# A change to a kernel

A Trainium2 kernel in raw Bass. Each change is traced through the code before it is run; then its result is given, and at the end why.

## The inputs

From the reference program:

~~~python
kernel_name = 'mk_cond_seq_d2_seqx_r2_f8a922'
~~~

The reference program's inputs, by name, type and shape:

~~~text
x: float32 [2, 2048, 512]
cond_256: float32 [2, 128]
L0_cond_norm_w: float32 [512, 128]
L0_cond_up_w: float32 [4096, 512]
L0_cond_down_w: float32 [512, 2048]
L1_cond_Wd: float32 [128, 512]
L1_cond_bd: float32 [128]
L1_cond_Wu: float32 [512, 128]
L1_cond_bu: float32 [512]
L1_cond_Wdd: float32 [65536, 128]
L1_cond_bdd: float32 [65536]
L1_cond_Wdu: float32 [65536, 128]
L1_cond_bdu: float32 [65536]
~~~

## The kernel

This version passes the check below. Parts that the changes do not touch are left out, as marked.

~~~python
from contextlib import ExitStack
import numpy as np
import concourse.bass as bass
from concourse import mybir
from concourse.alu_op_type import AluOpType as ALU
F32 = mybir.dt.float32
F16 = mybir.dt.float16
F8 = mybir.dt.float8e4
I32 = mybir.dt.int32
ACT = mybir.ActivationFunctionType
AX_X = mybir.AxisListType.X
AR = bass.bass_isa.ReduceOp
P = 128
B, S, D = 2, 2048, 512
FF = 2048
H = 128
BN = 128
TB = 512
WIDTHS = [TB] * (B * S // TB - 1) + [TB // 2] * 2
NB = len(WIDTHS)
FIRST = [sum(WIDTHS[:i]) for i in range(NB)]
BATCH = [t // S for t in FIRST]
LT = TB // 2
KD = D // P
NP = FF // P
UW = 2 * P
QG = 4
EPS_RMS = 1e-6
EPS_QUANT = 1e-5
DELTA_SCALE = 0.1
ROUND = 1.5 * 2.0 ** 23
EXP_MASK = 0x7F800000
RSQRT_SEED = 0x5F3759DF
NEWTON = 3
U_EXP, X_EXP = 14, 9
NG_HALF = BN * D // (4 * 512)
NG = 2 * NG_HALF
STEPS = NB * NP
DW_FIRST, DW_LAST = 4, 48
ASSEMBLE = DW_LAST + 1
def groups_of_step(p):
    n = DW_LAST - DW_FIRST + 1
    if not DW_FIRST <= p <= DW_LAST:
        return range(0)
    at = p - DW_FIRST
    return range(at * NG // n, (at + 1) * NG // n)
def adapter_step(i):
    return {0: 52, 1: 58}.get(i, (i + 2) * NP + 2)
def mid_free(n):
    return adapter_step(n) // NP - 1
STAT_PAIR = 10
def aux_plan():
    uses = [("stat", 0), ("scale", 0), ("rs", 0)]
    for p in range(STEPS):
        i, j = divmod(p, NP)
        uses += [("dw", g) for g in groups_of_step(p)]
        if j == STAT_PAIR and i + 1 < NB:
            uses.append(("stat", i + 1))
        for n in range(NB):
            if p == adapter_step(n):
                uses.append(("mid", n))
            if p == adapter_step(n) + 1:
                uses += [("up", n, k) for k in range(KD)]
        if j == NP - 2 and i + 1 < NB:
            uses.append(("rs", i + 1))
        if j == NP - 1:
            if i > 0:
                uses += [("y", i - 1, k) for k in range(KD)]
    uses += [("mid", NB - 2)] + [("up", NB - 2, k) for k in range(KD)]
    uses += [("y", NB - 1, k) for k in range(KD)]
    uses += [("mid", NB - 1)] + [("up", NB - 1, k) for k in range(KD)]
    return {key: n for n, key in enumerate(uses)}
def build(nc, x, cond, norm_w, up_w, down_w, Wd, bd, Wu, bu, Wdd, bdd, Wdu, bdu, out):
    aux = aux_plan()
    aux_keys = list(aux)
    with ExitStack() as ctx:
        def sb(name, shape, dt=F32):
            return ctx.enter_context(nc.sbuf_tensor(name, shape, dt))
        def sem(name):
            return ctx.enter_context(nc.semaphore(name))
# ... lines 81 to 83 left out
        x_sb = sb("x_sb", [P, 4, KD, TB])
# ... lines 85 to 92 left out
        stage = sb("stage", [P, 2, TB])
        l1_wd = sb("l1_wd", [P, B, KD, BN])
        l1_wu = sb("l1_wu", [P, B, D])
        mid = sb("mid", [P, TB])
        hmax = sb("hmax", [P, TB])
        hstep = sb("hstep", [P, TB])
        qscale = sb("qscale", [P, TB])
# ... lines 100 to 102 left out
        bd_sb = sb("bd_sb", [P, 1])
# ... lines 104 to 118 left out
        wmean = sb("wmean", [P, 1])
# ... lines 120 to 122 left out
        rs = sb("rs", [P, 2, KD])
# ... lines 124 to 128 left out
        up_ps = [ctx.enter_context(nc.psum_tensor(f"up_ps{n}", [P, TB], F32)) for n in range(4)]
        aux_ps = [ctx.enter_context(nc.psum_tensor(f"aux_ps{n}", [P, TB], F32)) for n in range(4)]
        def bank(*key):
            return aux_ps[aux[key] % 4]
# ... lines 133 to 136 left out
        s_x = [sem(f"s_load_x{n}") for n in range(4)]
        s_x0 = [sem(f"s_load_first{k}") for k in range(KD)]
        s_move = [sem(f"s_move{n}") for n in range(2)]
        s_store = [sem(f"s_store{n}") for n in range(4)]
        s_zero = sem("s_zero")
        s_const = sem("s_const")
        s_gate = sem("s_gate")
        s_val = sem("s_val")
        s_aux = sem("s_aux")
        s_um = sem("s_um")
        s_uma = sem("s_uma")
        s_umul = sem("s_umul")
        s_uhi = sem("s_uhi")
# ... lines 150 to 165 left out
        s_ma = sem("s_ma")
        s_qm = sem("s_qm")
        s_q = sem("s_q")
        s_x1 = sem("s_x1")
        s_relu = sem("s_relu")
        s_out = sem("s_out")
        s_dabs = sem("s_dabs")
# ... lines 173 to 177 left out
        s_chain = sem("s_chain")
        def aux_ready(eng, *key):
            eng.wait_ge(s_aux, aux[key] + 1)
        def reader_done(key):
            kind, i = key[:2]
            return {
                "scale": (s_cs, 1),
                "stat": (s_ms, i + 1),
                "rs": (s_xs, KD * (i + 1)),
                "dw": (s_stage, i + 1),
                "y": (s_x1, KD * i + key[-1] + 1),
                "mid": (s_relu, i + 1),
                "up": (s_out, KD * i + key[-1] + 1),
            }[kind]
        block = ctx.enter_context(nc.Block())
        def pieces(i, dram, k=None):
            ks = slice(0, KD) if k is None else slice(k, k + 1)
            return [(x_sb[:, i % 4, ks, t:t + LT], dram[(FIRST[i] + t) // LT][:, ks, :])
                    for t in range(0, WIDTHS[i], LT)]
        def moved(i, first=0):
            return 16 * sum(WIDTHS[n] // LT for n in range(first, i + 1) if n % 4 == i % 4)
        @block.sync
        def _(sp):
            def load_u(j):
                if j >= 4:
                    sp.wait_ge(s_ulo, j - 3)
                sp.dma_start(u_raw[:, j % 4, :, :], up_w[j]).then_inc(s_u[j % 4], 16)
            def load_d(n):
                if 2 <= n < 10:
                    sp.wait_ge(s_dabs, n - 1)
                elif n >= 10:
                    sp.wait_ge(s_wq, n - 9)
                sp.dma_start(d_raw[:, n % 2, :], down_w[n % 8]).then_inc(s_d[n % 2], 16)
            def load_w(n):
                if n >= 4:
                    sp.wait_ge(s_aux, aux["dw", (n - 4) // 2] + 1)
                src = Wdd if n < NG else Wdu
                sp.dma_start(w_ring[:, n % 4, :], src[n % NG]).then_inc(s_w[n % 4], 16)
            def load_x(i):
                if i >= 4:
                    sp.wait_ge(s_store[i % 4], moved(i - 4))
                if i == 3:
                    sp.wait_ge(s_wq, 8)
                if i == 0:
                    for k in range(KD):
                        for dst, src in pieces(i, x, k):
                            sp.dma_start(dst, src).then_inc(s_x0[k], 16)
                    return
                for dst, src in pieces(i, x):
                    sp.dma_start(dst, src).then_inc(s_x[i % 4], 16)
            def store(i):
                sp.wait_ge(s_out, KD * (i + 1))
                for src, dst in pieces(i, out):
                    sp.dma_start(dst, src).then_inc(s_store[i % 4], 16)
            load_x(0)
            load_u(0)
            sp.dma_start(norm_raw, norm_w).then_inc(s_small, 16)
            sp.wait_ge(s_zero, 1)
            sp.dma_start(cond_sb[:, 0:B], cond).then_inc(s_small, 16)
            sp.dma_start(bd_sb[:, :], bd).then_inc(s_small, 16)
            sp.dma_start(bu_sb[:, :], bu).then_inc(s_small, 16)
            load_u(1)
            load_u(2)
            for g in groups_of_step(DW_FIRST):
                load_w(2 * g)
                load_w(2 * g + 1)
            for p in range(STEPS):
# ... lines 245 to 255 left out
                if p == DW_LAST:
                    for n, parts in ((2 * NG, (Wd, bdd)), (2 * NG + 1, (Wu, bdu))):
                        sp.wait_ge(s_aux, aux["dw", (n - 4) // 2] + 1)
                        for c, part in enumerate(parts):
                            sp.dma_start(w_ring[:, n % 4, 512 * c:512 * c + 512], part)\
                                .then_inc(s_w[n % 4], 16)
                for n in range(NB):
                    if p == adapter_step(n) + 3:
                        store(n)
                        if n == 0:
                            load_x(4)
                if j == 4 and i + 1 < NB and i + 1 != 4:
                    load_x(i + 1)
            for i in (NB - 2, NB - 1):
                store(i)
            for n in range(4):
                sp.wait_ge(s_store[n], moved(max(range(n, NB, 4))))
        @block.gpsimd
        def _(pool):
            pool.memset(ones[:, :], 1.0).then_inc(s_const, 1)
# ... lines 276 to 293 left out
            pool.wait_ge(s_dsum, 1)
            pool.partition_all_reduce(dsum_all[:, :], dsum[:, :], P, AR.add).then_inc(s_dsuma, 1)
            for i in range(1, NB):
                all_h(i)
        @block.scalar
        def _(act):
            def squares(i):
                w = WIDTHS[i]
                if i:
                    act.wait_ge(s_x[i % 4], moved(i, 1))
                for k in range(KD):
                    if i == 0:
                        act.wait_ge(s_x0[k], moved(0))
                    n = (KD - 1) * i + k - 1
                    if k == 0:
                        if i:
                            act.wait_ge(s_gm, 2 * (i - 1) + 1)
                        dst = work[:, 0:w]
                    else:
                        if k <= 2 and i:
                            act.wait_ge(s_xlo, KD * i)
                        if k > 2:
                            act.wait_ge(s_sqr, n - 1)
                        dst = tmp[:, k % 2, 0:w]
                    act.activation(dst, x_sb[:, i % 4, k, 0:w], ACT.Square).then_inc(s_sq, 1)
            def x_high(i):
                w = WIDTHS[i]
                for k in range(KD):
                    act.wait_ge(s_xs, KD * i + k + 1)
                    act.activation(x_hi[:, k, 0:w], tmp[:, k % 2, 0:w], ACT.Copy)\
                        .then_inc(s_xhi, 1)
            def u_high(j):
                act.wait_ge(s_umul, 3 * j + 1)
                act.activation(u_hi[:, j, :, :], u_raw[:, j % 4, :, :], ACT.Copy,
                               scale=um_mul[:, j:j + 1]).then_inc(s_uhi, 1)
# ... lines 329 to 332 left out
            def stage_group(g):
# ... lines 334 to 339 left out
                for b in range(B):
# ... lines 341 to 343 left out
                    else:
                        dst = l1_wu[g - NG_HALF:g - NG_HALF + 97:32, b, :]
                    act.dma_start(dst, rows).then_inc(s_move[g % 2], 16)
            def adapter_relu(n):
                aux_ready(act, "mid", n)
                if n:
                    aux_ready(act, "up", n - 1, KD - 1)
                w = WIDTHS[n]
                act.wait_ge(s_x1, KD * mid_free(n))
                act.activation(mid[:, 0:w], bank("mid", n)[:, 0:w], ACT.Relu, bias=bd_sb[:, 0:1])\
                    .then_inc(s_relu, 1)
            act.wait_ge(s_const, 1)
            act.activation(ms_half[:, 0:1], ones[:, :], ACT.Gelu).then_inc(s_table, 1)
            squares(0)
            u_high(0)
            x_high(0)
            u_high(1)
            for p in range(STEPS):
                i, j = divmod(p, NP)
                act.wait_ge(s_gate, p + 1)
                if i == 0:
                    act.wait_ge(s_umul, 3 * (j + 1))
                if p >= 2:
                    act.wait_ge(s_h, p - 1)
                w = WIDTHS[i]
                act.activation(gelu[:, p % 2, 0:w], up_ps[2 * (p % 2)][:, 0:w], ACT.Gelu,
# ... lines 370 to 374 left out
                if j > 0:
                    for g in groups_of_step(p - 1):
                        stage_group(g)
                if j == STAT_PAIR - 2 and i + 1 < NB:
                    squares(i + 1)
                for n in range(NB):
                    if p == adapter_step(n) + 1:
                        adapter_relu(n)
                if j == NP - 1 and i + 1 < NB:
                    x_high(i + 1)
                if j == NP - 1:
                    for g in groups_of_step(p):
                        stage_group(g)
            adapter_relu(NB - 2)
            adapter_relu(NB - 1)
        @block.tensor
        def _(pe):
            def take(*key):
                n = aux[key]
                if n >= 4:
                    pe.wait_ge(*reader_done(aux_keys[n - 4]))
                return aux_ps[n % 4]
# ... lines 397 to 421 left out
            def adapter_group(g):
                ps = take("dw", g)
                for q in range(4):
                    n = 2 * g + q // 2
                    if q % 2 == 0:
                        pe.wait_ge(s_w[n % 4], 16 * (n // 4 + 1))
                    mm = pe.matmul(ps[32 * q:32 * q + 32, :], cond_sb[:, :],
                                   w_ring[:, n % 4, 512 * (q % 2):512 * (q % 2) + 512],
                                   start=True, stop=True)
                mm.then_inc(s_aux, 1)
            def stat(i):
                ps = take("stat", i)
                pe.wait_ge(s_sqr, (KD - 1) * (i + 1))
                for t in range(WIDTHS[i] // P):
                    mm = pe.matmul(ps[:, t:t + 1], work[:, P * t:P * t + P], ones[:, :],
                                   start=True, stop=True)
                mm.then_inc(s_aux, 1)
            def spread_rs(i):
                ps = take("rs", i)
                pe.wait_ge(s_rs, i + 1)
                for t in range(WIDTHS[i] // P):
                    mm = pe.transpose(ps[:, P * t:P * t + P],
                                      rs[:, i % 2, t:t + 1].to_broadcast([P, P]), ident[:, :])
                mm.then_inc(s_aux, 1)
            def down(i, k):
# ... lines 447 to 451 left out
                for c in range(NP):
                    mm = pe.matmul(ps[:, 0:w], wq[:, c, P * k:P * k + P], q_sb[:, c, 0:w],
                                   start=(c == 0), stop=(c == NP - 1))
                mm.then_inc(s_aux, 1)
            def last_down(i):
                w = WIDTHS[i]
                banks = [take("y", i, k) for k in range(KD)]
                for c in range(NP):
                    pe.wait_ge(s_q, NP * i + c + 1)
                    for k in range(KD):
                        mm = pe.matmul(banks[k][:, 0:w], wq[:, c, P * k:P * k + P],
                                       q_sb[:, c, 0:w],
                                       start=(c == 0), stop=(c == NP - 1))
                        if c == NP - 1:
                            mm.then_inc(s_aux, 1)
            def adapter_mid(i):
                ps = take("mid", i)
                w = WIDTHS[i]
                pe.wait_ge(s_l1w, 4)
                for k in range(KD):
                    pe.wait_ge(s_x1, KD * i + k + 1)
                    mm = pe.matmul(ps[:, 0:w], l1_wd[:, BATCH[i], k, :], x_sb[:, i % 4, k, 0:w],
                                   start=(k == 0), stop=(k == KD - 1))
                mm.then_inc(s_aux, 1)
            def adapter_up(i):
                pe.wait_ge(s_relu, i + 1)
                for k in range(KD):
                    ps = take("up", i, k)
                    w = WIDTHS[i]
                    pe.matmul(ps[:, 0:w], l1_wu[:, BATCH[i], P * k:P * k + P], mid[:, 0:w],
                              start=True, stop=True).then_inc(s_aux, 1)
            pe.wait_ge(s_const, 3)
            stat(0)
            pe.wait_ge(s_small, 64)
            ps = take("scale", 0)
            for k in range(KD):
                mm = pe.matmul(ps[:, B * k:B * k + B], norm_raw[:, P * k:P * k + P],
                               cond_sb[:, 0:B], start=True, stop=True)
            mm.then_inc(s_aux, 1)
            spread_rs(0)
            for p in range(STEPS):
                i, j = divmod(p, NP)
                pair(p)
                for g in groups_of_step(p):
                    adapter_group(g)
                if j == STAT_PAIR and i + 1 < NB:
                    stat(i + 1)
                for n in range(NB):
                    if p == adapter_step(n):
                        adapter_mid(n)
                    if p == adapter_step(n) + 1:
                        adapter_up(n)
                if j == NP - 2 and i + 1 < NB:
                    spread_rs(i + 1)
                if j == NP - 1:
                    if i > 0:
                        for k in range(KD):
                            down(i - 1, k)
            adapter_mid(NB - 2)
            adapter_up(NB - 2)
            last_down(NB - 1)
            adapter_mid(NB - 1)
            adapter_up(NB - 1)
        @block.vector
        def _(dve):
            links = [0]
            def link(ins):
                ins.then_inc(s_chain, 1)
                links[0] += 1
                dve.wait_ge(s_chain, links[0])
# ... lines 522 to 528 left out
            def u_max(j):
                dve.wait_ge(s_u[j % 4], 16 * (j // 4 + 1))
                dve.tensor_reduce(um[:, j:j + 1],
                                  u_raw[:, j % 4, :, :].rearrange("p k m -> p (k m)"), AX_X,
                                  ALU.max, apply_absolute_value=True).then_inc(s_um, 1)
            def u_scale(j):
                dve.wait_ge(s_uma, j + 1)
                power_of_two(um_pow[:, j:j + 1], um_mul[:, j:j + 1], um_all[:, j:j + 1], U_EXP,
                             lambda ins: ins.then_inc(s_umul, 1))
                for b in range(B):
                    dve.tensor_scalar(unscale[:, b, j:j + 1], um_pow[:, j:j + 1],
                                      2.0 ** -(U_EXP + X_EXP), cs_pow[:, b:b + 1],
                                      ALU.mult, ALU.mult).then_inc(s_umul, 1)
            def u_low(j):
                dve.wait_ge(s_uhi, j + 1)
                dve.wait_ge(s_umul, 3 * j + 1)
                flat = lambda t: t.rearrange("p k m -> p (k m)")
                dve.scalar_tensor_tensor(out=flat(u_lo[:, j, :, :]),
                                         in0=flat(u_raw[:, j % 4, :, :]),
                                         scalar=um_mul[:, j:j + 1], in1=flat(u_hi[:, j, :, :]),
                                         op0=ALU.mult, op1=ALU.subtract).then_inc(s_ulo, 1)
            def condition():
                aux_ready(dve, "scale", 0)
                ins = dve.tensor_scalar(cs[:, :, :].rearrange("p k b -> p (k b)"),
                                        bank("scale", 0)[:, 0:KD * B], 1.0, None, ALU.add)
                ins.then_inc(s_cs, 1)
                dve.wait_ge(s_cs, 1)
                dve.tensor_reduce(cs_max[:, :], cs[:, :, :].rearrange("p k b -> p b k"), AX_X,
                                  ALU.max, apply_absolute_value=True).then_inc(s_cm, 1)
# ... lines 558 to 560 left out
                for b in range(B):
                    link(dve.tensor_scalar(cs_x[:, :, b], cs[:, :, b], cs_mul[:, b:b + 1], None,
                                           ALU.mult))
            def add_squares(i):
                for k in range(1, KD):
                    dve.wait_ge(s_sq, KD * i + k + 1)
                    n = (KD - 1) * i + k
                    if k > 1:
                        dve.wait_ge(s_sqr, n - 1)
                    w = WIDTHS[i]
                    dve.tensor_tensor(work[:, 0:w], work[:, 0:w], tmp[:, k % 2, 0:w], ALU.add)\
                        .then_inc(s_sqr, 1)
# ... lines 573 to 575 left out
                ins = dve.tensor_scalar(ms[:, 0:w], bank("stat", i)[:, 0:w], 1.0 / D, EPS_RMS,
                                        ALU.mult, ALU.add)
# ... lines 578 to 592 left out
                    if n < NEWTON - 1:
                        link(ins)
                ins.then_inc(s_rs, 1)
            def prepare(i, aside=None):
                w = WIDTHS[i]
                aux_ready(dve, "rs", i)
                dve.wait_ge(s_sqr, (KD - 1) * (i + 1))
                if i:
                    dve.wait_ge(s_val, NP * i)
                def low(k):
                    dve.wait_ge(s_xhi, KD * i + k + 1)
                    dve.wait_ge(s_xs, KD * i + k + 1)
                    dve.tensor_tensor(x_lo[:, k, 0:w], tmp[:, k % 2, 0:w], x_hi[:, k, 0:w],
                                      ALU.subtract).then_inc(s_xlo, 1)
                for k in range(KD):
# ... lines 608 to 611 left out
                        scalar=cs_x[:, k, BATCH[i]:BATCH[i] + 1], in1=x_sb[:, i % 4, k, 0:w],
                        op0=ALU.mult, op1=ALU.mult)
                    ins.then_inc(s_xs, 1)
                    if k == 0 and aside:
                        aside()
                    if k >= 1:
                        low(k - 1)
                low(KD - 1)
            def multiply(p):
                i, j = divmod(p, NP)
                dve.wait_ge(s_val, p + 1)
                dve.wait_ge(s_gelu, p + 1)
                if i == 0:
                    dve.wait_ge(s_umul, 3 * (j + 1))
                else:
                    dve.wait_ge(s_q, p + 1 - NP)
                w = WIDTHS[i]
                dve.scalar_tensor_tensor(out=h_sb[:, j, 0:w], in0=up_ps[2 * (p % 2) + 1][:, 0:w],
                                         scalar=unscale[:, BATCH[i], j:j + 1],
                                         in1=gelu[:, p % 2, 0:w], op0=ALU.mult, op1=ALU.mult)\
                    .then_inc(s_h, 1)
# ... lines 633 to 652 left out
            def scales(i):
                w = WIDTHS[i]
                dve.wait_ge(s_ma, i + 1)
                link(dve.tensor_scalar(hstep[:, 0:w], work[:, 0:w], EPS_QUANT, 1.0 / 127.0,
                                       ALU.max, ALU.mult))
                link(dve.reciprocal(qscale[:, 0:w], hstep[:, 0:w]))
            def y_scale(i):
                w = WIDTHS[i]
                if i >= 2:
                    aux_ready(dve, "up", i - 1, KD - 1)
                link(dve.tensor_scalar(mid[:, 0:w], hstep[:, 0:w], wmean[:, 0:1], None, ALU.mult))
            def q_product(i, c):
                w = WIDTHS[i]
                h = h_sb[:, c, 0:w]
                dve.tensor_tensor(h, h, qscale[:, 0:w], ALU.mult).then_inc(s_qm, 1)
            def q_round(i, c):
                w = WIDTHS[i]
                if c == 0 and i:
                    aux_ready(dve, "y", i - 1, KD - 1)
                dve.wait_ge(s_qm, NP * i + c + 1)
                dve.tensor_scalar(q_sb[:, c, 0:w], h_sb[:, c, 0:w], ROUND, -ROUND, ALU.add,
                                  ALU.add).then_inc(s_q, 1)
            def residual(i, k):
                aux_ready(dve, "y", i, k)
                w = WIDTHS[i]
                y, xk = bank("y", i, k)[:, 0:w], x_sb[:, i % 4, k, 0:w]
                link(dve.tensor_tensor(y, y, mid[:, 0:w], ALU.mult))
                dve.tensor_tensor(xk, y, xk, ALU.add).then_inc(s_x1, 1)
            def finish(i, k):
                aux_ready(dve, "up", i, k)
                w = WIDTHS[i]
                xk = x_sb[:, i % 4, k, 0:w]
                dve.scalar_tensor_tensor(out=xk, in0=bank("up", i, k)[:, 0:w],
                                         scalar=bu_sb[:, k:k + 1], in1=xk,
                                         op0=ALU.add, op1=ALU.add).then_inc(s_out, 1)
            def down_mean():
                dve.wait_ge(s_dabs, 8)
# ... lines 690 to 702 left out
            def assemble():
                for n in range(2):
                    dve.wait_ge(s_move[n], 16 * B * NG // 2)
                for n, dst in ((0, l1_wd[:, :, :, :].rearrange("p b k n -> p b (k n)")),
# ... lines 707 to 709 left out
                    for b in range(B):
                        link(dve.tensor_tensor(dst[:, b, :], dst[:, b, :],
                                               w_ring[:, slot, 512:1024], ALU.add))
                        dve.scalar_tensor_tensor(out=dst[:, b, :], in0=dst[:, b, :],
                                                 scalar=DELTA_SCALE, in1=w_ring[:, slot, 0:512],
                                                 op0=ALU.mult, op1=ALU.add).then_inc(s_l1w, 1)
            dve.memset(cond_sb[:, :], 0.0).then_inc(s_zero, 1)
            add_squares(0)
            u_max(0)
            condition()
            rsqrt(0)
            condition_scale()
            u_scale(0)
            u_max(1)
            prepare(0, lambda: u_low(0))
            u_scale(1)
            for p in range(STEPS):
                i, j = divmod(p, NP)
# ... lines 728 to 737 left out
                multiply(p)
                if i == 0 and j + 2 < NP:
                    u_scale(j + 2)
                if j == STAT_PAIR - 2 and i + 1 < NB:
                    add_squares(i + 1)
                if j == STAT_PAIR + 1 and i + 1 < NB:
                    rsqrt(i + 1)
                if j % QG == QG - 1 and j < NP - 1:
                    group_max(i, j // QG)
                if i == 1 and j < 8:
                    down_quantise(j)
                if p == ASSEMBLE:
                    assemble()
                for n in range(NB):
                    if p == adapter_step(n) + 2:
                        for k in range(KD):
                            finish(n, k)
                if j == NP - 1:
                    if i + 1 < NB:
                        prepare(i + 1)
                    group_max(i, j // QG)
                    if i == 0:
                        down_mean()
                    if i > 0:
                        y_scale(i - 1)
                        residual(i - 1, 0)
                    scales(i)
                    if i == 0:
                        down_scale()
                    else:
                        for k in range(1, KD):
                            residual(i - 1, k)
            i = NB - 1
            q_product(i, 0)
            for c in range(NP):
                if c + 1 < NP:
                    q_product(i, c + 1)
                q_round(i, c)
                if 4 <= c < 4 + KD:
                    finish(i - 1, c - 4)
            y_scale(i)
            for k in range(KD):
                residual(i, k)
            for k in range(KD):
                finish(i, k)
def kernel(x, cond_256, L0_cond_norm_w, L0_cond_up_w, L0_cond_down_w, L1_cond_Wd, L1_cond_bd,
           L1_cond_Wu, L1_cond_bu, L1_cond_Wdd, L1_cond_bdd, L1_cond_Wdu, L1_cond_bdu):
    import concourse.bacc as bacc
    from concourse.bass_utils import run_bass_kernel_spmd
    lay = {
        "x": np.asarray(x).reshape(B * S // LT, LT, KD, P).transpose(0, 3, 2, 1),
        "cond": np.asarray(cond_256).T,
        "norm_w": np.asarray(L0_cond_norm_w).T,
        "up_w": np.asarray(L0_cond_up_w).reshape(2, NP, P, KD, P).transpose(1, 4, 3, 0, 2)
# ... lines 792 to 806 left out
    arrays, args = {}, []
    for name, a in lay.items():
        a = np.ascontiguousarray(a)
        arrays[f"in_{name}"] = a
        args.append(nc.dram_tensor(f"in_{name}", a.shape, mybir.dt.from_np(a.dtype),
                                   kind="ExternalInput").ap())
    args.append(nc.dram_tensor("out", (B * S // LT, P, KD, LT), F32, kind="ExternalOutput").ap())
    build(nc, *args)
    got = run_bass_kernel_spmd(nc, [arrays], core_ids=[0]).results[0]["out"]
    return np.ascontiguousarray(got.transpose(0, 3, 2, 1)).reshape(B, S, D)
~~~

## The check

Each version is built for the chip and then run in the instruction-level simulator with its race detector on. The run must end, and the outputs must be finite and agree with the reference within bounds. A version can fail by a data race, a semaphore race, a deadlock, NaN or inf, wrong values, a read of memory that it has not written, or a refusal by the build. The simulator fills memory that was never written with NaN and refuses most reads of bytes that still belong to an earlier tile.

## Change 1, to the kernel above

~~~diff
--- before.py
+++ after.py
@@ -20,7 +20,6 @@
 NB = len(WIDTHS)
 FIRST = [sum(WIDTHS[:i]) for i in range(NB)]
 BATCH = [t // S for t in FIRST]
-LT = TB // 2
 KD = D // P
 NP = FF // P
 UW = 2 * P
@@ -36,39 +35,49 @@
 NG_HALF = BN * D // (4 * 512)
 NG = 2 * NG_HALF
 STEPS = NB * NP
-DW_FIRST, DW_LAST = 4, 48
+EARLY = 2
+DW_FIRST, DW_LAST = 4, 82
 ASSEMBLE = DW_LAST + 1
 def groups_of_step(p):
-    n = DW_LAST - DW_FIRST + 1
     if not DW_FIRST <= p <= DW_LAST:
         return range(0)
-    at = p - DW_FIRST
-    return range(at * NG // n, (at + 1) * NG // n)
-def adapter_step(i):
-    return {0: 52, 1: 58}.get(i, (i + 2) * NP + 2)
-def mid_free(n):
-    return adapter_step(n) // NP - 1
-STAT_PAIR = 10
+    def before(q):
+        q -= q % NP == NP - 1
+        return EARLY + max(q - DW_FIRST, 0) * (NG - EARLY) // (DW_LAST + 1 - DW_FIRST)
+    return range(before(p), before(p + 1))
+PARKED = (0, 1, 2)
+ADAPTER_STEP = {3: ASSEMBLE + 2, 0: 5 * NP + 12, 4: 6 * NP + 2, 5: 7 * NP + 2, 6: 8 * NP + 2}
+BACK_STEP = {0: 5 * NP + 9, 2: 7 * NP + 6, 1: 8 * NP + 6}
+TAIL = (2, 7, 1, 8)
+ADAPTERS = list(ADAPTER_STEP) + list(TAIL)
+TENANTS = [[("x", 0), ("x", 4), ("x", 8)],
+           [("x", 1), ("x", 5), ("back", 2)],
+           [("x", 2), ("x", 6), ("back", 1)],
+           [("x", 3), ("back", 0), ("x", 7)]]
+FIRST_IN = [1, 0, 0, 0]
+def seat(kind, i):
+    return next((slot, t.index((kind, i))) for slot, t in enumerate(TENANTS) if (kind, i) in t)
+SQUARES = 8
+GROUP_MAX = (3, 7, 13)
+STAT_PAIR = 12
 def aux_plan():
-    uses = [("stat", 0), ("scale", 0), ("rs", 0)]
+    def adapter(n):
+        return [("mid", n)] + [("up", n, k) for k in range(KD)]
+    uses = [("scale", 0), ("stat", 0), ("rs", 0)] + [("dw", g) for g in range(EARLY)]
     for p in range(STEPS):
         i, j = divmod(p, NP)
         uses += [("dw", g) for g in groups_of_step(p)]
         if j == STAT_PAIR and i + 1 < NB:
             uses.append(("stat", i + 1))
-        for n in range(NB):
-            if p == adapter_step(n):
-                uses.append(("mid", n))
-            if p == adapter_step(n) + 1:
-                uses += [("up", n, k) for k in range(KD)]
+        for n, step in ADAPTER_STEP.items():
+            if p == step:
+                uses += adapter(n)
         if j == NP - 2 and i + 1 < NB:
             uses.append(("rs", i + 1))
-        if j == NP - 1:
-            if i > 0:
-                uses += [("y", i - 1, k) for k in range(KD)]
-    uses += [("mid", NB - 2)] + [("up", NB - 2, k) for k in range(KD)]
-    uses += [("y", NB - 1, k) for k in range(KD)]
-    uses += [("mid", NB - 1)] + [("up", NB - 1, k) for k in range(KD)]
+        if j == NP - 1 and i > 0:
+            uses += [("y", i - 1, k) for k in range(KD)]
+    for n in TAIL:
+        uses += adapter(n)
     return {key: n for n, key in enumerate(uses)}
 def build(nc, x, cond, norm_w, up_w, down_w, Wd, bd, Wu, bu, Wdd, bdd, Wdu, bdu, out):
     aux = aux_plan()
@@ -93,7 +102,7 @@
         stage = sb("stage", [P, 2, TB])
         l1_wd = sb("l1_wd", [P, B, KD, BN])
         l1_wu = sb("l1_wu", [P, B, D])
-        mid = sb("mid", [P, TB])
+        yscale = sb("yscale", [P, TB])
         hmax = sb("hmax", [P, TB])
         hstep = sb("hstep", [P, TB])
         qscale = sb("qscale", [P, TB])
@@ -138,11 +147,13 @@
         s_x0 = [sem(f"s_load_first{k}") for k in range(KD)]
         s_move = [sem(f"s_move{n}") for n in range(2)]
         s_store = [sem(f"s_store{n}") for n in range(4)]
+        s_last_store = sem("s_last_store")
         s_zero = sem("s_zero")
         s_const = sem("s_const")
         s_gate = sem("s_gate")
         s_val = sem("s_val")
         s_aux = sem("s_aux")
+        s_last = sem("s_last")
         s_um = sem("s_um")
         s_uma = sem("s_uma")
         s_umul = sem("s_umul")
@@ -166,6 +177,7 @@
         s_ma = sem("s_ma")
         s_qm = sem("s_qm")
         s_q = sem("s_q")
+        s_y = sem("s_y")
         s_x1 = sem("s_x1")
         s_relu = sem("s_relu")
         s_out = sem("s_out")
@@ -180,22 +192,28 @@
             eng.wait_ge(s_aux, aux[key] + 1)
         def reader_done(key):
             kind, i = key[:2]
+            def position(n):
+                return ADAPTERS.index(n) if n in ADAPTERS else 0
             return {
                 "scale": (s_cs, 1),
                 "stat": (s_ms, i + 1),
                 "rs": (s_xs, KD * (i + 1)),
                 "dw": (s_stage, i + 1),
                 "y": (s_x1, KD * i + key[-1] + 1),
-                "mid": (s_relu, i + 1),
-                "up": (s_out, KD * i + key[-1] + 1),
+                "mid": (s_relu, position(i) + 1),
+                "up": (s_out, KD * position(i) + key[-1] + 1),
             }[kind]
         block = ctx.enter_context(nc.Block())
-        def pieces(i, dram, k=None):
-            ks = slice(0, KD) if k is None else slice(k, k + 1)
-            return [(x_sb[:, i % 4, ks, t:t + LT], dram[(FIRST[i] + t) // LT][:, ks, :])
-                    for t in range(0, WIDTHS[i], LT)]
-        def moved(i, first=0):
-            return 16 * sum(WIDTHS[n] // LT for n in range(first, i + 1) if n % 4 == i % 4)
+        def arrived(kind, i):
+            slot, n = seat(kind, i)
+            return s_x[slot], 16 * (n + 1 - FIRST_IN[slot])
+        def left(kind, i):
+            slot, n = seat(kind, i)
+            return s_store[slot], 16 * (n + 1)
+        def on_chip(kind, i):
+            return x_sb[:, seat(kind, i)[0], :, 0:WIDTHS[i]]
+        def in_dram(dram, i):
+            return dram[:, :, FIRST[i]:FIRST[i] + WIDTHS[i]]
         @block.sync
         def _(sp):
             def load_u(j):
@@ -213,30 +231,38 @@
                     sp.wait_ge(s_aux, aux["dw", (n - 4) // 2] + 1)
                 src = Wdd if n < NG else Wdu
                 sp.dma_start(w_ring[:, n % 4, :], src[n % NG]).then_inc(s_w[n % 4], 16)
-            def load_x(i):
-                if i >= 4:
-                    sp.wait_ge(s_store[i % 4], moved(i - 4))
-                if i == 3:
+            def load(kind, i):
+                slot, n = seat(kind, i)
+                if n:
+                    sp.wait_ge(*left(*TENANTS[slot][n - 1]))
+                if (kind, i) == ("x", 3):
                     sp.wait_ge(s_wq, 8)
-                if i == 0:
-                    for k in range(KD):
-                        for dst, src in pieces(i, x, k):
-                            sp.dma_start(dst, src).then_inc(s_x0[k], 16)
-                    return
-                for dst, src in pieces(i, x):
-                    sp.dma_start(dst, src).then_inc(s_x[i % 4], 16)
+                if kind == "back":
+                    sp.wait_ge(*left("x", i))
+                    sp.dma_start(on_chip(kind, i), in_dram(out, i)).then_inc(s_x[slot], 16)
+                else:
+                    sp.dma_start(on_chip(kind, i), in_dram(x, i)).then_inc(s_x[slot], 16)
+            def load_first():
+                for k in range(KD):
+                    sp.dma_start(on_chip("x", 0)[:, k, :], in_dram(x, 0)[:, k, :])\
+                        .then_inc(s_x0[k], 16)
+            def park(i):
+                sp.wait_ge(s_x1, KD * (i + 1))
+                sp.dma_start(in_dram(out, i), on_chip("x", i)).then_inc(left("x", i)[0], 16)
             def store(i):
-                sp.wait_ge(s_out, KD * (i + 1))
-                for src, dst in pieces(i, out):
-                    sp.dma_start(dst, src).then_inc(s_store[i % 4], 16)
-            load_x(0)
-            load_u(0)
+                tenant = ("back" if i in PARKED else "x", i)
+                sp.wait_ge(s_out, KD * (ADAPTERS.index(i) + 1))
+                sp.dma_start(in_dram(out, i), on_chip(*tenant)).then_inc(left(*tenant)[0], 16)
+            load_first()
             sp.dma_start(norm_raw, norm_w).then_inc(s_small, 16)
             sp.wait_ge(s_zero, 1)
             sp.dma_start(cond_sb[:, 0:B], cond).then_inc(s_small, 16)
             sp.dma_start(bd_sb[:, :], bd).then_inc(s_small, 16)
             sp.dma_start(bu_sb[:, :], bu).then_inc(s_small, 16)
+            load_u(0)
             load_u(1)
+            for n in range(2 * EARLY):
+                load_w(n)
             load_u(2)
             for g in groups_of_step(DW_FIRST):
                 load_w(2 * g)
@@ -259,17 +285,27 @@
                         for c, part in enumerate(parts):
                             sp.dma_start(w_ring[:, n % 4, 512 * c:512 * c + 512], part)\
                                 .then_inc(s_w[n % 4], 16)
-                for n in range(NB):
-                    if p == adapter_step(n) + 3:
+                if j == 2 and i - 2 in PARKED:
+                    park(i - 2)
+                if j == 4 and i + 1 < NB:
+                    load("x", i + 1)
+                for n in ADAPTERS:
+                    if p == ADAPTER_STEP.get(n, STEPS) + 3:
                         store(n)
-                        if n == 0:
-                            load_x(4)
-                if j == 4 and i + 1 < NB and i + 1 != 4:
-                    load_x(i + 1)
-            for i in (NB - 2, NB - 1):
-                store(i)
-            for n in range(4):
-                sp.wait_ge(s_store[n], moved(max(range(n, NB, 4))))
+                    if p == BACK_STEP.get(n):
+                        load("back", n)
+            for n in TAIL[:-1]:
+                store(n)
+            n = TAIL[-1]
+            for k in range(KD):
+                sp.wait_ge(s_out, KD * (NB - 1) + k + 1)
+                sp.dma_start(in_dram(out, n)[:, k, :], on_chip("x", n)[:, k, :])\
+                    .then_inc(s_last_store, 16)
+            for slot, tenants in enumerate(TENANTS):
+                if tenants[-1][1] == n:
+                    sp.wait_ge(s_last_store, 16 * KD)
+                else:
+                    sp.wait_ge(*left(*tenants[-1]))
         @block.gpsimd
         def _(pool):
             pool.memset(ones[:, :], 1.0).then_inc(s_const, 1)
@@ -297,13 +333,13 @@
                 all_h(i)
         @block.scalar
         def _(act):
-            def squares(i):
-                w = WIDTHS[i]
-                if i:
-                    act.wait_ge(s_x[i % 4], moved(i, 1))
-                for k in range(KD):
+            def squares(i, ks):
+                w = WIDTHS[i]
+                for k in ks:
                     if i == 0:
-                        act.wait_ge(s_x0[k], moved(0))
+                        act.wait_ge(s_x0[k], 16)
+                    elif k == 0:
+                        act.wait_ge(*arrived("x", i))
                     n = (KD - 1) * i + k - 1
                     if k == 0:
                         if i:
@@ -345,19 +381,21 @@
                         dst = l1_wu[g - NG_HALF:g - NG_HALF + 97:32, b, :]
                     act.dma_start(dst, rows).then_inc(s_move[g % 2], 16)
             def adapter_relu(n):
+                a = ADAPTERS.index(n)
                 aux_ready(act, "mid", n)
-                if n:
-                    aux_ready(act, "up", n - 1, KD - 1)
+                if a >= 2:
+                    aux_ready(act, "up", ADAPTERS[a - 2], KD - 1)
                 w = WIDTHS[n]
-                act.wait_ge(s_x1, KD * mid_free(n))
-                act.activation(mid[:, 0:w], bank("mid", n)[:, 0:w], ACT.Relu, bias=bd_sb[:, 0:1])\
-                    .then_inc(s_relu, 1)
+                act.activation(stage[:, a % 2, 0:w], bank("mid", n)[:, 0:w], ACT.Relu,
+                               bias=bd_sb[:, 0:1]).then_inc(s_relu, 1)
             act.wait_ge(s_const, 1)
             act.activation(ms_half[:, 0:1], ones[:, :], ACT.Gelu).then_inc(s_table, 1)
-            squares(0)
+            squares(0, range(KD))
             u_high(0)
             x_high(0)
             u_high(1)
+            for g in range(EARLY):
+                stage_group(g)
             for p in range(STEPS):
                 i, j = divmod(p, NP)
                 act.wait_ge(s_gate, p + 1)
@@ -375,18 +413,18 @@
                 if j > 0:
                     for g in groups_of_step(p - 1):
                         stage_group(g)
-                if j == STAT_PAIR - 2 and i + 1 < NB:
-                    squares(i + 1)
-                for n in range(NB):
-                    if p == adapter_step(n) + 1:
+                if 0 <= j - SQUARES < KD - 1 and i + 1 < NB:
+                    squares(i + 1, range(2) if j == SQUARES else (j - SQUARES + 1,))
+                for n, step in ADAPTER_STEP.items():
+                    if p == step + 1:
                         adapter_relu(n)
                 if j == NP - 1 and i + 1 < NB:
                     x_high(i + 1)
                 if j == NP - 1:
                     for g in groups_of_step(p):
                         stage_group(g)
-            adapter_relu(NB - 2)
-            adapter_relu(NB - 1)
+            for n in TAIL:
+                adapter_relu(n)
         @block.tensor
         def _(pe):
             def take(*key):
@@ -455,7 +493,7 @@
                 mm.then_inc(s_aux, 1)
             def last_down(i):
                 w = WIDTHS[i]
-                banks = [take("y", i, k) for k in range(KD)]
+                banks = up_ps
                 for c in range(NP):
                     pe.wait_ge(s_q, NP * i + c + 1)
                     for k in range(KD):
@@ -463,32 +501,39 @@
                                        q_sb[:, c, 0:w],
                                        start=(c == 0), stop=(c == NP - 1))
                         if c == NP - 1:
-                            mm.then_inc(s_aux, 1)
+                            mm.then_inc(s_last, 1)
             def adapter_mid(i):
+                kind = "back" if i in PARKED else "x"
                 ps = take("mid", i)
                 w = WIDTHS[i]
                 pe.wait_ge(s_l1w, 4)
+                if kind == "back":
+                    pe.wait_ge(*arrived(kind, i))
                 for k in range(KD):
-                    pe.wait_ge(s_x1, KD * i + k + 1)
-                    mm = pe.matmul(ps[:, 0:w], l1_wd[:, BATCH[i], k, :], x_sb[:, i % 4, k, 0:w],
+                    if kind == "x":
+                        pe.wait_ge(s_x1, KD * i + k + 1)
+                    mm = pe.matmul(ps[:, 0:w], l1_wd[:, BATCH[i], k, :], on_chip(kind, i)[:, k, :],
                                    start=(k == 0), stop=(k == KD - 1))
                 mm.then_inc(s_aux, 1)
             def adapter_up(i):
-                pe.wait_ge(s_relu, i + 1)
+                a = ADAPTERS.index(i)
+                w = WIDTHS[i]
+                pe.wait_ge(s_relu, a + 1)
                 for k in range(KD):
                     ps = take("up", i, k)
-                    w = WIDTHS[i]
-                    pe.matmul(ps[:, 0:w], l1_wu[:, BATCH[i], P * k:P * k + P], mid[:, 0:w],
+                    pe.matmul(ps[:, 0:w], l1_wu[:, BATCH[i], P * k:P * k + P], stage[:, a % 2, 0:w],
                               start=True, stop=True).then_inc(s_aux, 1)
             pe.wait_ge(s_const, 3)
-            stat(0)
             pe.wait_ge(s_small, 64)
             ps = take("scale", 0)
             for k in range(KD):
                 mm = pe.matmul(ps[:, B * k:B * k + B], norm_raw[:, P * k:P * k + P],
                                cond_sb[:, 0:B], start=True, stop=True)
             mm.then_inc(s_aux, 1)
+            stat(0)
             spread_rs(0)
+            for g in range(EARLY):
+                adapter_group(g)
             for p in range(STEPS):
                 i, j = divmod(p, NP)
                 pair(p)
@@ -496,10 +541,10 @@
                     adapter_group(g)
                 if j == STAT_PAIR and i + 1 < NB:
                     stat(i + 1)
-                for n in range(NB):
-                    if p == adapter_step(n):
+                for n, step in ADAPTER_STEP.items():
+                    if p == step:
                         adapter_mid(n)
-                    if p == adapter_step(n) + 1:
+                    if p == step + 1:
                         adapter_up(n)
                 if j == NP - 2 and i + 1 < NB:
                     spread_rs(i + 1)
@@ -507,11 +552,11 @@
                     if i > 0:
                         for k in range(KD):
                             down(i - 1, k)
-            adapter_mid(NB - 2)
-            adapter_up(NB - 2)
-            last_down(NB - 1)
-            adapter_mid(NB - 1)
-            adapter_up(NB - 1)
+            for n in TAIL:
+                if n == TAIL[-2]:
+                    last_down(NB - 1)
+                adapter_mid(n)
+                adapter_up(n)
         @block.vector
         def _(dve):
             links = [0]
@@ -561,8 +606,8 @@
                 for b in range(B):
                     link(dve.tensor_scalar(cs_x[:, :, b], cs[:, :, b], cs_mul[:, b:b + 1], None,
                                            ALU.mult))
-            def add_squares(i):
-                for k in range(1, KD):
+            def add_squares(i, ks):
+                for k in ks:
                     dve.wait_ge(s_sq, KD * i + k + 1)
                     n = (KD - 1) * i + k
                     if k > 1:
@@ -593,7 +638,7 @@
                     if n < NEWTON - 1:
                         link(ins)
                 ins.then_inc(s_rs, 1)
-            def prepare(i, aside=None):
+            def prepare(i, aside={}):
                 w = WIDTHS[i]
                 aux_ready(dve, "rs", i)
                 dve.wait_ge(s_sqr, (KD - 1) * (i + 1))
@@ -612,10 +657,10 @@
                         scalar=cs_x[:, k, BATCH[i]:BATCH[i] + 1], in1=x_sb[:, i % 4, k, 0:w],
                         op0=ALU.mult, op1=ALU.mult)
                     ins.then_inc(s_xs, 1)
-                    if k == 0 and aside:
-                        aside()
                     if k >= 1:
                         low(k - 1)
+                    if k in aside:
+                        aside[k]()
                 low(KD - 1)
             def multiply(p):
                 i, j = divmod(p, NP)
@@ -658,9 +703,7 @@
                 link(dve.reciprocal(qscale[:, 0:w], hstep[:, 0:w]))
             def y_scale(i):
                 w = WIDTHS[i]
-                if i >= 2:
-                    aux_ready(dve, "up", i - 1, KD - 1)
-                link(dve.tensor_scalar(mid[:, 0:w], hstep[:, 0:w], wmean[:, 0:1], None, ALU.mult))
+                link(dve.tensor_scalar(yscale[:, 0:w], hstep[:, 0:w], wmean[:, 0:1], None, ALU.mult))
             def q_product(i, c):
                 w = WIDTHS[i]
                 h = h_sb[:, c, 0:w]
@@ -672,16 +715,28 @@
                 dve.wait_ge(s_qm, NP * i + c + 1)
                 dve.tensor_scalar(q_sb[:, c, 0:w], h_sb[:, c, 0:w], ROUND, -ROUND, ALU.add,
                                   ALU.add).then_inc(s_q, 1)
-            def residual(i, k):
-                aux_ready(dve, "y", i, k)
-                w = WIDTHS[i]
-                y, xk = bank("y", i, k)[:, 0:w], x_sb[:, i % 4, k, 0:w]
-                link(dve.tensor_tensor(y, y, mid[:, 0:w], ALU.mult))
-                dve.tensor_tensor(xk, y, xk, ALU.add).then_inc(s_x1, 1)
+            def residual_product(i, k):
+                w = WIDTHS[i]
+                if i == NB - 1:
+                    dve.wait_ge(s_last, k + 1)
+                    y = up_ps[k][:, 0:w]
+                else:
+                    aux_ready(dve, "y", i, k)
+                    y = bank("y", i, k)[:, 0:w]
+                dve.tensor_tensor(y, y, yscale[:, 0:w], ALU.mult).then_inc(s_y, 1)
+                return y
+            def residual(i, ks):
+                y = residual_product(i, ks[0])
+                for k in ks:
+                    ahead = residual_product(i, k + 1) if k + 1 in ks else None
+                    xk = on_chip("x", i)[:, k, :]
+                    dve.wait_ge(s_y, KD * i + k + 1)
+                    dve.tensor_tensor(xk, y, xk, ALU.add).then_inc(s_x1, 1)
+                    y = ahead
             def finish(i, k):
                 aux_ready(dve, "up", i, k)
                 w = WIDTHS[i]
-                xk = x_sb[:, i % 4, k, 0:w]
+                xk = on_chip("back" if i in PARKED else "x", i)[:, k, :]
                 dve.scalar_tensor_tensor(out=xk, in0=bank("up", i, k)[:, 0:w],
                                          scalar=bu_sb[:, k:k + 1], in1=xk,
                                          op0=ALU.add, op1=ALU.add).then_inc(s_out, 1)
@@ -714,14 +769,13 @@
                                                  scalar=DELTA_SCALE, in1=w_ring[:, slot, 0:512],
                                                  op0=ALU.mult, op1=ALU.add).then_inc(s_l1w, 1)
             dve.memset(cond_sb[:, :], 0.0).then_inc(s_zero, 1)
-            add_squares(0)
+            add_squares(0, range(1, KD))
+            condition()
             u_max(0)
-            condition()
-            rsqrt(0)
             condition_scale()
             u_scale(0)
-            u_max(1)
-            prepare(0, lambda: u_low(0))
+            rsqrt(0)
+            prepare(0, {0: lambda: u_low(0), 1: lambda: u_max(1)})
             u_scale(1)
             for p in range(STEPS):
                 i, j = divmod(p, NP)
@@ -738,54 +792,54 @@
                 multiply(p)
                 if i == 0 and j + 2 < NP:
                     u_scale(j + 2)
-                if j == STAT_PAIR - 2 and i + 1 < NB:
-                    add_squares(i + 1)
+                if 1 <= j - SQUARES < KD and i + 1 < NB:
+                    add_squares(i + 1, (j - SQUARES,))
                 if j == STAT_PAIR + 1 and i + 1 < NB:
                     rsqrt(i + 1)
-                if j % QG == QG - 1 and j < NP - 1:
-                    group_max(i, j // QG)
+                if j in GROUP_MAX:
+                    group_max(i, GROUP_MAX.index(j))
                 if i == 1 and j < 8:
                     down_quantise(j)
                 if p == ASSEMBLE:
                     assemble()
-                for n in range(NB):
-                    if p == adapter_step(n) + 2:
+                for n, step in ADAPTER_STEP.items():
+                    if p == step + 2:
                         for k in range(KD):
                             finish(n, k)
                 if j == NP - 1:
                     if i + 1 < NB:
                         prepare(i + 1)
-                    group_max(i, j // QG)
+                    group_max(i, NP // QG - 1)
                     if i == 0:
                         down_mean()
-                    if i > 0:
-                        y_scale(i - 1)
-                        residual(i - 1, 0)
-                    scales(i)
-                    if i == 0:
+                        scales(i)
                         down_scale()
                     else:
-                        for k in range(1, KD):
-                            residual(i - 1, k)
+                        y_scale(i - 1)
+                        residual(i - 1, range(0, 1))
+                        scales(i)
+                        residual(i - 1, range(1, KD))
             i = NB - 1
             q_product(i, 0)
             for c in range(NP):
                 if c + 1 < NP:
                     q_product(i, c + 1)
                 q_round(i, c)
-                if 4 <= c < 4 + KD:
-                    finish(i - 1, c - 4)
+                for a in range(2):
+                    if c - 6 - 5 * a in (0, 1):
+                        for k in (0, 1):
+                            finish(TAIL[a], 2 * (c - 6 - 5 * a) + k)
             y_scale(i)
-            for k in range(KD):
-                residual(i, k)
-            for k in range(KD):
-                finish(i, k)
+            residual(i, range(KD))
+            for n in TAIL[2:]:
+                for k in range(KD):
+                    finish(n, k)
 def kernel(x, cond_256, L0_cond_norm_w, L0_cond_up_w, L0_cond_down_w, L1_cond_Wd, L1_cond_bd,
            L1_cond_Wu, L1_cond_bu, L1_cond_Wdd, L1_cond_bdd, L1_cond_Wdu, L1_cond_bdu):
     import concourse.bacc as bacc
     from concourse.bass_utils import run_bass_kernel_spmd
     lay = {
-        "x": np.asarray(x).reshape(B * S // LT, LT, KD, P).transpose(0, 3, 2, 1),
+        "x": np.asarray(x).reshape(B * S, KD, P).transpose(2, 1, 0),
         "cond": np.asarray(cond_256).T,
         "norm_w": np.asarray(L0_cond_norm_w).T,
         "up_w": np.asarray(L0_cond_up_w).reshape(2, NP, P, KD, P).transpose(1, 4, 3, 0, 2)
@@ -810,7 +864,7 @@
         arrays[f"in_{name}"] = a
         args.append(nc.dram_tensor(f"in_{name}", a.shape, mybir.dt.from_np(a.dtype),
                                    kind="ExternalInput").ap())
-    args.append(nc.dram_tensor("out", (B * S // LT, P, KD, LT), F32, kind="ExternalOutput").ap())
+    args.append(nc.dram_tensor("out", (P, KD, B * S), F32, kind="ExternalOutput").ap())
     build(nc, *args)
     got = run_bass_kernel_spmd(nc, [arrays], core_ids=[0]).results[0]["out"]
-    return np.ascontiguousarray(got.transpose(0, 3, 2, 1)).reshape(B, S, D)
+    return np.ascontiguousarray(got.transpose(2, 1, 0)).reshape(B, S, D)
~~~

### Trace

1. Hunks in order.
- `LT` goes. `groups_of_step` is rebuilt with `EARLY = 2` and `DW_LAST = 82`. New tables: `PARKED`, `ADAPTER_STEP`, `BACK_STEP`, `TAIL`, `TENANTS`, `GROUP_MAX`. `STAT_PAIR` becomes 12.
- `aux_plan` is reordered; the last block's `y` keys leave it.
- `mid` becomes `yscale`; semaphores `s_last_store`, `s_last` and `s_y` are new.
- `reader_done` counts adapters by position.
- SP: one DMA per block; park, back and store on the `x_sb` slots; DRAM layout (P, KD, B*S).
- ACT: squares spread over steps; relu output goes into `stage`.
- PE: scale before stat, early groups, last down product into `up_ps`.
- DVE: new start order, spread adds, `residual_product` with `s_y`, new tail.
- Host: layouts of `x` and `out`.

2. Constants. `WIDTHS` is seven 512 and two 256, so NB = 9, STEPS = 144, NG = 64. `ADAPTER_STEP` gives 3:85, 0:92, 4:98, 5:114, 6:130. `ADAPTERS` is 3,0,4,5,6,2,7,1,8, which names every block once. Back steps are 0:89, 2:118, 1:134.

3. Do the groups cover 0..63 once? `before(4)` is 2 and `before(83)` is 2+79*62//79 = 64. Step 14 is empty because `before(15)` uses q = 14, and step 15 takes both shares. The ranges telescope. At j = 15 ACT stages the groups of step 14 (none) and of step 15, so j = 0 skips nothing. Steps 80, 81, 82 carry 61, 62, 63. `load_w(0..3)` is issued early without a wait and group 2 falls in step 5. The loop's own `load_w` lines are left out.

4. Does the aux order match PE? Plan: scale 0, stat 1, rs 2, dw0 3, dw1 4. PE issues exactly that. dw1 returns to bank 0 and waits `s_cs` 1. An adapter's ups are issued one step after its mid, so nothing may come between. Step 85 to 86: no dw remains. Step 92 has j = 12, and stat(6) precedes mid in both plan and code; ups are at 93 and rs at 94. Steps 98, 114, 130 have j = 2. In the tail `last_down` does not touch `s_aux`. The orders agree.

5. Can the takes deadlock? Tightest is block 5: mid3, up3 x4, stat6, mid0, up0 x4, rs6, y4 x4. up(0,2) waits stat6's reader, `s_ms` 7, from `rsqrt(6)` on DVE at step 93. That needs `multiply(93)`, whose `pair(93)` PE issues before `adapter_up`. rs6 waits `s_out` 5 from `finish(0, 0)` at DVE step 94, again after `pair(94)` was issued. y(4,3) waits `s_xs` 28 from `prepare(6)`, which precedes `residual(4, ...)`. Around an earlier j = 15 with two dw groups, y2 and y3 may wait for `s_stage`; ACT stages them after `x_high`, which only needs `prepare`. No cycle.

6. Slots of `x_sb`. `prepare` and `squares` still use `i % 4`; the seats of every x are 0,1,2,3,0,1,2,3,0, so these agree. Slot 3: x3 loaded at step 36; residual at 79; mid at 85; finish at 87; `store(3)` at 88 takes `s_store[3]` to 16; back0 at 89 waits 16 there and `s_store[0]` 16 from `park(0)` at 34; `store(0)` at 95 waits `s_out` 8; x7 at 100 waits 32. Slot 0: x4 at 52 waits the park, x8 at 116 waits 32 from `store(4)` at 101. Slot 1: x5 at 68 after `park(1)` at 50; back2 at 118 after `store(5)` at 117. Slot 2: x6 at 84 after `park(2)` at 66; back1 at 134 after `store(6)` at 133.

7. Arrival counts: `FIRST_IN` subtracts one in slot 0, so x4 waits 16 and x8 waits 32; slots 1 and 2 give 16, 32, 48; back0 waits 32 and x7 48. No two DMAs of one slot's semaphore overlap, since each next load waits for the previous tenant's store. The Trainium skill's DMA page warns that two DMAs in flight on one semaphore can satisfy a wait early. `s_last_store` takes four, but is waited only at the full 64.

8. DRAM: the back load reads `out` after `left("x", i)`, the full park count. The final store of those bytes waits `s_out`, reached through finish, up, relu, mid, and `pe.wait_ge(*arrived(kind, i))`. So park, read and write-back are ordered. For TAIL the waits are 24, 28, 32, then 33 to 36, matching positions 5 to 8; the closing waits are 64, 48, 48, 48.

9. Is `stage` free when relu writes it? First use is at ACT step 86. The move DMAs read `stage`; `assemble` waits `s_move[n]` for the whole total, then increments `s_l1w`; PE waits 4 before mid; ACT waits mid. Later uses of a half wait for the last up of `ADAPTERS[a - 2]`. It is F32 like the old `mid`, and no group is staged after step 83.

10. Is `up_ps` free for `last_down`? It waits `s_q` 129, from `q_round(8, 0)`, which follows `multiply(143)`; that waited `s_gelu` 144, so ACT has left banks 0 and 2. Did `multiply(143)` itself finish? `group_max` reads its `h_sb` output, and its wait is left out; `scales(8)` then waits `s_ma` 9 and `q_round` waits the `s_qm` product. DVE takes up_ps[k] only after `s_last` k+1, given by that bank's final matmul; the Trainium skill's TensorE page says matmuls complete in program order. Other banks are still being written then, but a collision is per bank.

11. `s_y`: residual(i, [0]) makes one product, residual(i, 1..3) three, so the add waits 4i+k+1 exactly; block 8 runs to 36. `yscale` is rewritten only after the add waited for the last product of the previous block, and `link` covers its own read. PSUM product: one PSUM input and one SBUF input on VectorE, 4-byte output, legal.

12. Squares: ACT does k = 0,1 at j = 8, 2 at 9, 3 at 10; DVE adds 1, 2, 3 at 9, 10, 11. k = 3 waits `s_sqr` 3i+1, the add of k = 1 that frees tmp[1]. stat at 12, rsqrt and then group 2 at 13: the old relative order. What `group_max` uses as scratch is left out, but its place among these steps is kept; chunks 8..11 exist by step 13 and survive until the next block.

13. Start. DVE issues `condition` and `u_max(0)` before the first Pool-dependent wait, so either Pool order serves. `u_scale` reads `cs_pow` after `condition_scale`. `u_max(1)` falls inside `prepare`, before `u_scale(1)`; ACT's `u_high(1)` only follows `x_high(0)`. `load_u(0)` sits behind `s_zero`, DVE's first instruction. No loop.

14. Tail. mid7 waits `s_out` 21 from `finish(2, 0)` at c = 6; mid1 waits `s_out` 25 from `finish(7, 0)` at c = 11; neither finish needs `last_down`. mid8 waits `finish(1, 0)`, which follows `residual(8, ...)`; that needs only `s_last`. finish order is 2, 7, 1, 8, as `ADAPTERS` has it.

15. Host: `x` becomes (P, KD, 4096) and `out` is transposed back by (2, 1, 0); slices are [P, KD, w] on both sides. Whether a hidden line still names a removed helper cannot be seen.

16. Nothing followed to a failure. The riskiest access is the reload of parked blocks from `out` into a slot just vacated; `sp.wait_ge(*left("x", i))` with the previous tenant's `left` closes it. The forecast is a pass, with the left-out lines as remaining doubt.

Verdict before the run: it passes the check (chance of passing: 87 in 100).

### Result

The version passed the check.

## Why change 1 passed

A near version deadlocked:

~~~text
DeadlockException: Deadlock detected!
simulate(): machine quiescent with 9 timeline(s) still parked — deadlock:
  Core 0: DVE waits for PE, PE waits for DVE.
  Core 0: DVE is stuck at I-8252 (EventSemaphore, just before kernel.py:674): s_val (Sem129) is 95 and must be >= 96. PE I-4966 (Matmult, kernel.py:448) would add 1, but comes 28 instructions after I-4936, where PE is stuck; 48 more instructions would add to it.
  Core 0: PE is stuck at I-4936 (EventSemaphore, just before kernel.py:481): s_out (Sem158) is 4 and must be >= 5. DVE I-8312 (TensorScalarPtr, kernel.py:740) would add 1, but comes 36 instructions after I-8252, where DVE is stuck; 31 more instructions would add to it.
[cut]
~~~

From that version to this one:

~~~diff
--- before.py
+++ after.py
@@ -37,5 +37,5 @@
 STEPS = NB * NP
 EARLY = 2
-DW_FIRST, DW_LAST = 4, 84
+DW_FIRST, DW_LAST = 4, 82
 ASSEMBLE = DW_LAST + 1
 def groups_of_step(p):
@@ -47,6 +47,6 @@
     return range(before(p), before(p + 1))
 PARKED = (0, 1, 2)
-ADAPTER_STEP = {3: ASSEMBLE + 2, 0: ASSEMBLE + 9, 4: 6 * NP + 2, 5: 7 * NP + 2, 6: 8 * NP + 2}
-BACK_STEP = {0: ASSEMBLE + 6, 2: 7 * NP + 6, 1: 8 * NP + 6}
+ADAPTER_STEP = {3: ASSEMBLE + 2, 0: 5 * NP + 12, 4: 6 * NP + 2, 5: 7 * NP + 2, 6: 8 * NP + 2}
+BACK_STEP = {0: 5 * NP + 9, 2: 7 * NP + 6, 1: 8 * NP + 6}
 TAIL = (2, 7, 1, 8)
 ADAPTERS = list(ADAPTER_STEP) + list(TAIL)
~~~

`aux_plan` lists an adapter as one run, `[("mid", n)] + [("up", n, k) for k in range(KD)]`, but PE issues the ups one step after the mid. Every wait count and bank comes from the plan, so no other aux use may fall between. Here block 0's adapter is at `5 * NP + 12` = 92: `stat(6)` precedes the mid at 92, the ups come at 93, and `spread_rs(6)` at 94. Plan and issue agree.

In the near version `DW_LAST` = 84 makes `ASSEMBLE` 85, and `ASSEMBLE + 9` = 94, where j = `NP - 2`. The plan still puts the four ups before `("rs", 6)`, while PE runs mid, then `spread_rs(6)`, with the ups due at 95. Four places before rs 6 in the plan stands up(0, 0), so `take` waits for `s_out` 5.

The message fits: PE is stuck with `s_out` 4 of 5, in that take: counted from the hunk headers, line 481 is the `pe.transpose` of `spread_rs`. The fifth increment is `finish(0, 0)`, on DVE at step 96, behind `multiply(95)`, which waits for `s_val` 96 from a matmul that PE has queued behind the stuck wait. The rule comes from the code; the cycle from the message.

Both hunks bear on it: 82 with the old `ASSEMBLE + 9` would also give 92, and the new line fixes 92 whatever `DW_LAST` is (neither half alone was run).

On a chip. No chip run of this version is shown, and a pass in the simulator leaves that open.

The trace in hindsight. The forecast was right. Step 4 decided it: "nothing may come between" a mid and its ups, checked at 85, 92 and the j = 2 steps; step 5 then found up(0, 0) behind rs 6 with `s_out` 5, the very wait of the near message. Step 16 ranked the reload of parked blocks as riskier, though the near run broke at the aux order.

Step 13 is false in "before the first Pool-dependent wait": `add_squares(0, ...)` already waits for ACT, which waits for `s_const` 1 from `pool.memset(ones[:, :], 1.0)`, and `condition` waits for PE behind `s_const` 3. The order held in the run.

Steps 3, 10, 12, 13 and 15 leaned on left-out lines; the pass settles those doubts for the simulator only.

To carry over. When a bank plan lists as one run what the engine issues over two steps, check for each moved step number that no other use of those banks falls between, above all where the number hangs on another constant.
